# A change to a kernel

A Trainium2 kernel in raw Bass. Each change is traced through the code before it is run; then its result is given, and at the end why.

## The inputs

From the reference program:

~~~python
kernel_name = 'mk_adj_preln_d4_adj_r2_8f47ef'
~~~

The reference program's inputs, by name, type and shape:

~~~text
x: float32 [16, 512, 128]
adj: float32 [512, 512]
L0_gnn_W1: float32 [256, 128]
L0_gnn_b1: float32 [256]
L0_gnn_g1: float32 [256]
L0_gnn_be1: float32 [256]
L0_gnn_W2: float32 [128, 256]
L0_gnn_b2: float32 [128]
L0_gnn_g2: float32 [128]
L0_gnn_be2: float32 [128]
L1_gnn_Wg0: float32 [128, 128]
L1_gnn_bg0: float32 [128]
L1_gnn_Wg1: float32 [128, 128]
L1_gnn_bg1: float32 [128]
L1_gnn_Wih: float32 [4, 512, 128]
L1_gnn_Whh: float32 [4, 512, 128]
L1_gnn_bih: float32 [4, 512]
L1_gnn_bhh: float32 [4, 512]
L2_gnn_alpha_train: float32 [512]
L2_gnn_w: float32 [128, 128]
L2_gnn_d: float32 [128]
L2_gnn_fc_in_w: float32 [128, 128]
L2_gnn_fc_in_b: float32 [128]
L3_gnn_W1: float32 [128, 256]
L3_gnn_W2: float32 [256, 512]
L3_gnn_W3: float32 [512, 128]
~~~

## The kernel

This version passes the check below. Parts that the changes do not touch are left out, as marked.

~~~python
import numpy as np
def graph_stack_kernel(nc, d):
    import concourse.bass as bass
    from concourse import mybir
    from concourse.alu_op_type import AluOpType as ALU
    from contextlib import ExitStack, contextmanager
    from math import comb
# ... lines 8 to 20 stand in the diff
    DT = 1.0 / STEPS
    PAIRS = B // 2
    QUADS = B // 4
    I_, F_, G_, O_ = range(GATES)
    KB = 3
    KI = (STEPS + KB) // KB
    assert KB * KI == STEPS + 1
    rows = {}
    at = 0
    for name, n in (("bih", 4 * SKIPS), ("bhh", 4 * SKIPS), ("b1", C1), ("g1", C1), ("be1", C1), ("b2", 1),
                    ("g2", 1), ("be2", 1), ("bg1", 1), ("alpha", NT), ("d", 1), ("fcb", 1)):
# ... lines 32 to 37 stand in the diff
        nc.tensor.matmul(out, w[0], m[0], start=first, stop=False)
        nc.tensor.matmul(out, w[0], m[1], start=False, stop=False)
        return nc.tensor.matmul(out, w[1], m[0], start=False, stop=last)
    with ExitStack() as top:
        def sb(ctx, name, shape, dt=f32, side=None):
            return ctx.enter_context(nc.sbuf_tensor(name, shape, dt, side=side))
        def sb2(ctx, name, shape, side=None):
# ... lines 45 to 47 left out
        def sem(ctx, name):
            in_stage.append(nc.alloc_semaphore(name=name, num=windows[0][len(in_stage)]))
            return in_stage[-1]
# ... lines 51 to 57 left out
        bank = [top.enter_context(nc.psum_tensor(f"bank{i}", [P, 512], f32)) for i in range(8)]
        X = sb(top, "X", [P, B, NT, D])
        adj = sb(top, "adj", [P, NT, N])
        ident = sb(top, "ident", [P, P])
        ones = sb(top, "ones", [P, P])
        vec = sb(top, "vec", [P, NVEC])
        lstm_bias = sb(top, "lstm_bias", [P, 4 * SKIPS])
# ... lines 65 to 72 left out
        XN = [sb(top, f"XN{s}", [P, NT, D]) for s in range(2)]
        HN = [sb2(top, f"HN{s}", [P, NT, D]) for s in range(2)]
# ... lines 75 to 81 left out
        def wait_apart(eng, semaphore, value):
            eng.wait_ge(semaphore, value)
            for engine, passed in s_passed:
                if engine is eng:
                    eng.sem_inc(passed, 1)
# ... lines 87 to 97 left out
        def ln_stats(dve, ln, q, of=None):
# ... lines 99 to 123 left out
        def ln_apply(act, ln, s, q, of=None):
# ... lines 125 to 131 left out
        def ln_split(eng, ln, s, q, used=None, used_at=None):
            if used is not None:
                eng.wait_ge(used, used_at)
            wait_apart(eng, ln.xn_ready[s], q + 1)
            eng.tensor_copy(HN[s][0][:], XN[s][:]).then_inc(ln.hi_ready[s], 1)
            eng.wait_ge(ln.hi_ready[s], q + 1)
            eng.tensor_tensor(HN[s][1][:], XN[s][:], as_f32(HN[s][0][:]), ALU.subtract).then_inc(ln.ready[s], 1)
# ... lines 139 to 158 left out
        def ln_split_all(pool, ln, used, per=1):
# ... lines 160 to 171 left out
        def aggregate(out, h, matT):
            for m in range(NT):
# ... lines 174 to 189 stand in the diff
        Wg1 = sb2(l1, "Wg1", [P, D])
        l0 = l1.enter_context(ExitStack())
        W1T = sb2(l0, "W1T", [P, C1 * P])
        W2T = sb(l0, "W2T", [P, C1, D])
        H1 = sb(l0, "H1", [P, C1, B, N])
# ... lines 195 to 202 left out
        AhT = sb2(l0a, "AhT", [P, NT, N])
# ... lines 204 to 216 stand in the diff
            dstd = sb(c, "dstd", [P, NT])
            dinv2 = sb(c, "dinv2", [P, 2, NT])
            dinv = dinv2[:, 0]
            s_A = [sem(c, f"adj_rows_loaded_{t}") for t in range(NT)]
            s_x = [sem(c, f"x_loaded_{k}") for k in range(QUADS + 1)]
# ... lines 222 to 246 stand in the diff
            s_agg = sem(c, "l0_aggregated")
# ... lines 248 to 252 left out
            WARM = 24
# ... lines 254 to 281 stand in the diff
                nc.gpsimd.memset(ones[:], 1.0).then_inc(s_const, 1)
                nc.gpsimd.memset(eps_col[:], EPS).then_inc(s_const, 1)
# ... lines 284 to 304 stand in the diff
                with pool.Fori(0, PAIRS - 2) as q:
                    ln_split(pool, ln, 1, q + 1, s_agg, 2 * q + 2)
                    ln_split(pool, ln, 0, q + 2, s_agg, 2 * q + 3)
# ... lines 308 to 340 stand in the diff
                def pair(q, first, left):
                    for s in range(2):
                        b = 2 * q + s
                        pe.wait_ge(s_alo, b + 1)
                        for h in range(C1):
                            pe.wait_ge(s_h1, C1 * b + h + 1)
                            products(bank[2 + 2 * s + h][:], (W1T[0][:, h * P:(h + 1) * P], W1T[1][:, h * P:(h + 1) * P]),
# ... lines 348 to 389 stand in the diff
                def h1(q, s):
                    b = 2 * q + s
                    for h in range(C1):
                        wait_apart(act, s_w1, C1 * b + h + 1)
                        out = H1[:, h, bass.ds(b, 1)].rearrange("p a n -> p (a n)")
                        nc.scalar.activation(out, bank[2 + 2 * s + h][:], ACT.Identity, bias=col("b1", h)).then_inc(s_h1, 1)
                def pair(q, first, left):
# ... lines 397 to 406 left out
                    if left >= 3:
# ... lines 408 to 425 stand in the diff
                    nc.vector.scalar_tensor_tensor(out=deg[:, u:u + 1], in0=rowsum[:, u:u + 1], scalar=1.0, in1=bank[u][:, 0:1],
                                                   op0=ALU.add, op1=ALU.add).then_inc(s_deg, 1)
                dve.wait_ge(s_dstd, 1)
# ... lines 429 to 451 stand in the diff
                ln_rstd(dve, ln, 1)
                def agg_lo(q, s):
                    dve.wait_ge(s_ahi, 2 * q + s + 1)
                    nc.vector.tensor_tensor(AG[s][1][:], bank[s][:], as_f32(AG[s][0][:]), ALU.subtract).then_inc(s_alo, 1)
# ... lines 456 to 472 left out
                agg_lo(0, 0)
# ... lines 474 to 483 stand in the diff
                nc.vector.tensor_scalar(bias_g1[:], bank[6][:], col("bg1"), None, ALU.mult)
                dve.wait_ge(s_x[3], 16)
                dve.wait_ge(s_x[4], 16)
                all_pairs(dve, pair)
        l0a.close()
        with stage() as c:
            Y1 = [sb(c, f"Y1_{s}", [P, C1, N]) for s in range(4)]
            s_mv = sem(c, "bn1_mv_ready")
            s_std = sem(c, "bn1_std_ready")
            s_sc = sem(c, "bn1_scale_ready")
# ... lines 494 to 512 stand in the diff
                act.wait_ge(s_mv, 1)
                nc.scalar.activation(bn_std[:, 0:C1], bn[:, 0:C1, 1], ACT.Sqrt, bias=eps_col[:]).then_inc(s_std, 1)
                act.wait_ge(s_sc, 4)
                def bn1(b):
                    if b >= 4:
                        act.wait_ge(s_w2, b - 3)
# ... lines 519 to 531 stand in the diff
                    last = nc.vector.bn_aggr(bn[:, h], st1[:, h].rearrange("p b k -> p (b k)"))
                last.then_inc(s_mv, 1)
                dve.wait_ge(s_std, 1)
                nc.vector.reciprocal(bn_rstd[:, 0:C1], bn_std[:, 0:C1]).then_inc(s_sc, 1)
                dve.wait_ge(s_sc, 1)
                g, be = rows["g1"][0], rows["be1"][0]
                nc.vector.tensor_tensor(bn_scale[:, 0:C1], bn_rstd[:, 0:C1], vec[:, g:g + C1], ALU.mult).then_inc(s_sc, 1)
                dve.wait_ge(s_sc, 2)
                nc.vector.tensor_tensor(bn_shift[:, 0:C1], bn[:, 0:C1, 0], bn_scale[:, 0:C1], ALU.mult).then_inc(s_sc, 1)
                dve.wait_ge(s_sc, 3)
                nc.vector.tensor_tensor(bn_shift[:, 0:C1], vec[:, be:be + C1], bn_shift[:, 0:C1], ALU.subtract).then_inc(s_sc, 1)
                def out2(b):
                    dve.wait_ge(s_w2, b + 1)
# ... lines 545 to 567 stand in the diff
                    for h in range(C1):
# ... lines 569 to 576 stand in the diff
            s_std = sem(c, "bn2_std_ready")
            s_sc = sem(c, "bn2_scale_ready")
            s_y = sem(c, "bn2_applied")
            s_t = sem(c, "bn2_transposed")
            s_x = sem(c, "l0_x_added")
            ln = LN(c, "first_l1")
            block = c.enter_context(nc.Block())
            @block.scalar
            def _(act):
                act.wait_ge(s_mv, 1)
                nc.scalar.activation(bn_std[:, C1:C1 + 1], bn[:, C1, 1:2], ACT.Sqrt, bias=eps_col[:]).then_inc(s_std, 1)
                act.wait_ge(s_sc, 4)
                def normed(i):
                    for s in range(4):
                        b = 4 * i + s
                        wait_apart(act, s_t, b + 1)
                        nc.scalar.activation(Y2[s][:], H1[:, 0, bass.ds(b, 1)].rearrange("p a n -> p (a n)"), ACT.Identity,
                                             bias=bn_shift[:, C1:C1 + 1], scale=bn_scale[:, C1:C1 + 1]).then_inc(s_y, 1)
                with act.Fori(0, QUADS - 1) as i:
                    normed(i)
                ln_std(act, ln, 0)
                normed(QUADS - 1)
                ln_apply(act, ln, 0, 0)
                ln_apply(act, ln, 1, 0)
            @block.tensor
            def _(pe):
                pe.sem_inc(s_t, 4)
                with pe.Fori(0, QUADS) as i:
                    for s in range(4):
                        b = 4 * i + s
                        pe.wait_ge(s_y, b + 1)
                        pe.wait_ge(s_x, b + 1)
                        for t in range(NT):
                            last = nc.tensor.transpose(bank[s][:, t * P:(t + 1) * P], Y2[s][:, t * P:(t + 1) * P], ident[:])
                        last.then_inc(s_t, 1)
# ... lines 612 to 618 left out
                nc.vector.tensor_tensor(bn_scale[:, C1:C1 + 1], bn_rstd[:, C1:C1 + 1], col("g2"), ALU.mult).then_inc(s_sc, 1)
# ... lines 620 to 622 left out
                nc.vector.tensor_tensor(bn_shift[:, C1:C1 + 1], col("be2"), bn_shift[:, C1:C1 + 1], ALU.subtract).then_inc(s_sc, 1)
# ... lines 624 to 757 left out
            def _(pool):
                ln_split_all(pool, ln, s_a1)
                pool.wait_ge(s_alpha, 1)
                nc.gpsimd.tensor_scalar(alpha_half[:], alpha_half[:], 0.5 * DT, None, ALU.mult).then_inc(s_alpha, 1)
                pool.wait_ge(s_alpha, 2)
                nc.gpsimd.tensor_scalar(diag_col[:], alpha_half[:], -1.0, 1.0 - DT, ALU.mult, ALU.add).then_inc(s_alpha, 1)
                pool.wait_ge(s_alpha, 3)
                for t in range(NT):
                    nc.gpsimd.tensor_scalar(Pn[:, t], adj[:, t], alpha_half[:, t:t + 1], None, ALU.mult).then_inc(s_Pn, 1)
                    nc.gpsimd.tensor_scalar(Pdiag[:, t], ident[:], diag_col[:, t:t + 1], None, ALU.mult).then_inc(s_Pn, 1)
                for t in range(NT):
                    blk = Pn[:, t, t * P:(t + 1) * P]
                    pool.wait_ge(s_Pn, 2 * t + 2)
                    nc.gpsimd.tensor_tensor(blk, blk, Pdiag[:, t], ALU.add).then_inc(s_Pn, 1)
                for t in range(NT):
                    pool.wait_ge(s_Pn, 2 * NT + t + 1)
                    nc.gpsimd.tensor_copy(Pns[0][:, t], Pn[:, t]).then_inc(s_Pnhi, 1)
                for t in range(NT):
                    pool.wait_ge(s_Pnhi, t + 1)
                    nc.gpsimd.tensor_tensor(Pns[1][:, t], Pn[:, t], as_f32(Pns[0][:, t]), ALU.subtract)
# ... lines 778 to 876 left out
        def Q(i):
            return ident[:] if i == 0 else C[:, STEPS + 1 - i, 2]
# ... lines 879 to 881 left out
        def fill_bank(i):
# ... lines 883 to 895 stand in the diff
# ... lines 896 to 899 left out
            gate_g = [sb(c, f"lstm_gate_g_{s}", [P, N]) for s in range(2)]
# ... lines 901 to 906 left out
            s_x = [sem(c, f"lstm_x_split_{s}") for s in range(2)]
# ... lines 908 to 915 left out
            block = c.enter_context(nc.Block())
# ... lines 917 to 923 left out
            def _(pool):
                def split_x(w, i, t, s):
                    n = w.done(i, t)
                    hi, lo = (w.view(part) for part in slot(w, i, t, s))
# ... lines 928 to 970 left out
            def _(pe):
# ... lines 972 to 975 left out
                def chain_step(i):
# ... lines 977 to 981 left out
                    if i == 0:
                        last = nc.tensor.matmul(out[:, 2 * D:3 * D], wTd[:], wT[:], start=True, stop=True)
                    elif i < STEPS:
                        last = nc.tensor.matmul(out[:, 2 * D:3 * D], Q(i), Q(1), start=True, stop=True)
                    last.then_inc(s_chain, 1)
                def beside_p1(k):
# ... lines 988 to 999 stand in the diff
                def turn(w, i):
                    for n, (t, s) in enumerate(w.steps):
                        last_order = w.before.order(-1) if i == 0 and t == 0 and w.before else w.order(t - 1)
                        x = slot(w, i, t, s)
                        pe.wait_ge(s_x[s], w.done(i, t) + 1)
# ... lines 1005 to 1059 left out
            def _(dve):
# ... lines 1061 to 1100 left out
                def split_PT(u):
# ... lines 1102 to 1104 left out
                    nc.vector.tensor_tensor(PT[1][:, u], bank[1 + 4 * (u % 2)][:], as_f32(PT[0][:, u]), ALU.subtract).then_inc(s_PTlo, 1)
# ... lines 1106 to 1109 left out
                def beside_p1(k):
# ... lines 1111 to 1120 stand in the diff
                        nc.vector.tensor_reduce(p1[:], Pn[:], AX.X, ALU.add).then_inc(s_p1, 1)
                    elif k == 6 + STEPS:
# ... lines 1123 to 1126 left out
                nc.vector.tensor_scalar(fcb_all[:], ones[:], col("fcb"), None, ALU.mult)
# ... lines 1128 to 1136 left out
        def placed(name, shape, at, dt=f32r):
# ... lines 1138 to 1141 left out
        WqT = (WqT_hi, WqT_lo)
        W_raw, W_split, at = [], [], P2T_at
        for name, shape in (("W1s", [P, H3A * P]), ("W2s", [P, H3A, H3B * P]), ("W3s", [P, H3B, D])):
            hi, at = placed(name + "_hi", shape, at)
            W_raw.append(placed(name + "_raw", shape, at, f32)[0])
            lo, at = placed(name + "_lo", shape, at)
# ... lines 1148 to 1154 left out
        with stage() as c:
# ... lines 1156 to 1171 left out
            s_adj = sem(c, "adj_loaded_again")
# ... lines 1173 to 1179 stand in the diff
            s_yhi = sem(c, "l2_y_hi_ready")
            s_ylo = sem(c, "l2_y_lo_ready")
            s_w = sem(c, "l2_w_done")
# ... lines 1183 to 1192 left out
            block = c.enter_context(nc.Block())
# ... lines 1194 to 1196 left out
            def power(n):
# ... lines 1198 to 1208 stand in the diff
            def _(pe):
                def h_turn(b):
                    pe.wait_ge(s_hx, b - H_EARLY + 1)
                    for t in range(NT):
                        last = nc.tensor.transpose(h_bank(b)[:, t * P:(t + 1) * P], H[:, b, t * P:(t + 1) * P], ident[:])
# ... lines 1214 to 1256 left out
                def quad(g, more):
# ... lines 1258 to 1261 left out
                    w(2 * g + 1, 0)
# ... lines 1263 to 1275 stand in the diff
                            pe.wait_ge(s_t1, NT * g + t - 1)
                        apply_cube(t, Z).then_inc(s_r1, 1)
                    if more:
                        y(2 * g + 2, 1)
                    else:
                        pe.wait_ge(ln.ready[0], PAIRS + 2)
                        pe.wait_ge(s_Tlo, NT)
# ... lines 1283 to 1303 left out
            def _(act):
# ... lines 1305 to 1313 left out
                def quad(g, more):
# ... lines 1315 to 1325 left out
                    if more:
                        ln_std(act, ln, q + 3)
# ... lines 1328 to 1336 stand in the diff
                        act.wait_ge(s_w3, 48)
                        for raw, (hi, lo) in zip(W_raw, W_split):
                            nc.scalar.activation(hi[:], raw[:], ACT.Copy).then_inc(s_w3hi, 1)
                    if more:
# ... lines 1341 to 1360 left out
            def _(pool):
                def residual(g, j):
                    pool.wait_ge(s_we, 2 + NT * (4 * g + j) + NT)
                    nc.gpsimd.tensor_tensor(WF[:, 0, j].rearrange("p t f -> p (t f)"), WF[:, 0, j].rearrange("p t f -> p (t f)"),
                                            X[:, bass.ds(4 * g + j, 1)].rearrange("p a t f -> p (a t f)"), ALU.add).then_inc(s_wx, 1)
                def quad(g, more):
                    for h in range(2):
                        q = 2 * g + h
# ... lines 1369 to 1374 stand in the diff
                ln_split(pool, ln, 1, 0)
                ln_split(pool, ln, 0, 1, s_y, KB)
                pool.wait_ge(s_adj, 16)
                for t in range(NT):
# ... lines 1379 to 1384 stand in the diff
                    nc.gpsimd.tensor_tensor(lo[:], raw[:], as_f32(hi[:]), ALU.subtract)
            @block.vector
            def _(dve):
                def y_lo(q, s):
                    for k in range(KB):
                        dve.wait_ge(s_yhi, KB * (2 * q + s) + k + 1)
# ... lines 1391 to 1400 left out
                def quad(g, more):
# ... lines 1402 to 1418 left out
                    for t in range(NT):
# ... lines 1420 to 1428 stand in the diff
                        y_lo(2 * g + 2, 1)
                    dve.wait_ge(s_wx, 4 * g + 4)
                    for t in range(NT):
                        dve.wait_ge(s_r2, NT * g + t + 1)
                        nc.vector.tensor_tensor(X[:, bass.ds(4 * g, 4), t], bank[6 + t % 2][:].rearrange("p (b f) -> p b f", b=4),
                                                WF[:, 0, :, t], ALU.add).then_inc(s_xo, 1)
# ... lines 1435 to 1496 left out
        with stage() as c:
# ... lines 1498 to 1674 left out
            def _(pool):
                ln_split_all(pool, ln, s_u1)
# ... lines 1677 to 1740 left out
            @block.sync
            def _(sp):
# ... lines 1743 to 1762 stand in the diff
~~~

## The check

Each version is built for the chip and then run in the instruction-level simulator with its race detector on. The run must end, and the outputs must be finite and agree with the reference within bounds. A version can fail by a data race, a semaphore race, a deadlock, NaN or inf, wrong values, a read of memory that it has not written, or a refusal by the build. The simulator fills memory that was never written with NaN and refuses most reads of bytes that still belong to an earlier tile.

## Change 1, to the kernel above

~~~diff
--- before.py
+++ after.py
@@ -8,13 +8,12 @@
     ACT = mybir.ActivationFunctionType
     AX = mybir.AxisListType
     f32, f32r = mybir.dt.float32, mybir.dt.float32r
-    B, N, D = d["x"].shape
-    P = 128
-    NT = N // P
-    C1 = d["L0_gnn_W1"].shape[0] // P
-    H3A = d["L3_gnn_W1"].shape[1] // P
-    H3B = d["L3_gnn_W2"].shape[1] // P
-    SKIPS = d["L1_gnn_Wih"].shape[0]
+    P, B, NT, D = d["x"].shape
+    N = NT * P
+    C1 = d["L0_W1T"].shape[1] // P
+    H3A = d["L3_W1"].shape[1] // P
+    H3B = d["L3_W2"].shape[2] // P
+    SKIPS = d["L1_WihT"].shape[1]
     GATES = 4
     EPS = 1e-5
     STEPS = 8
@@ -32,6 +31,7 @@
         rows[name] = (at, n)
         at += n
     NVEC = at
+    assert d["vectors"].shape == (P, NVEC)
     def as_f32(ap):
         return ap.bitcast(f32)
     def products(out, w, m, first, last):
@@ -174,16 +174,18 @@
                 last = products(out, (h[0][:, m], h[1][:, m]), (matT[0][:, m], matT[1][:, m]), m == 0, m == NT - 1)
             return last
         lstm = top.enter_context(ExitStack())
-        w_n = sb(lstm, "w_n", [P, D])
+        wT = sb(lstm, "wT", [P, D])
         fc_n = sb(lstm, "fc_n", [P, D])
         WihT_at = nc.sbuf_base
         WihT = sb2(lstm, "WihT", [P, SKIPS, GATES * D])
         WhhT = sb2(lstm, "WhhT", [P, SKIPS - 1, GATES * D])
-        wih_raw = nc.alloc_sbuf_tensor_at("Wih_raw", [P, SKIPS, GATES, P], f32, offset=WihT_at + 4 * SKIPS * GATES * D)
-        whh_raw = nc.alloc_sbuf_tensor_at("Whh_raw", [P, SKIPS - 1, GATES, P], f32,
+        wih_raw = nc.alloc_sbuf_tensor_at("Wih_raw", [P, SKIPS, GATES * D], f32, offset=WihT_at + 4 * SKIPS * GATES * D)
+        whh_raw = nc.alloc_sbuf_tensor_at("Whh_raw", [P, SKIPS - 1, GATES * D], f32,
                                           offset=WihT_at + 4 * (3 * SKIPS - 1) * GATES * D)
         l1 = lstm.enter_context(ExitStack())
+        AT_at = nc.sbuf_base
         AT = sb2(l1, "AT", [P, NT, N])
+        AT_raw = nc.alloc_sbuf_tensor_at("AT_raw", [P, NT, N], f32, offset=AT_at + 4 * NT * N)
         bias_g0 = sb(l1, "bias_g0", [P, NT, D])
         bias_g1 = sb(l1, "bias_g1", [P, N])
         Wg0 = sb(l1, "Wg0_hi_lo", [P, 2, D], f32r)
@@ -204,13 +206,10 @@
         with stage() as c:
             AG = [sb2(c, f"AG{s}", [P, N]) for s in range(2)]
             As = H1[:, 0, 0:NT]
-            vrows = sb(c, "vrows", [NVEC, P])
+            w1n = sb(c, "w1n", [P, C1 * P])
+            wgn = sb(c, "wgn", [P, 2, D])
             bg0_row = sb(c, "bg0_row", [1, D])
-            w1n = sb(c, "w1n", [P, C1, D])
-            w2n = sb(c, "w2n", [P, C1 * P])
-            wgn = sb(c, "wgn", [P, 2, D])
             A_offdiag = sb(c, "A_offdiag", [P, NT, P])
-            diag_add = sb(c, "diag_add", [P, P])
             rowsum = sb(c, "rowsum", [P, NT])
             rowsum_diag = sb(c, "rowsum_diag", [P, NT, P])
             deg = sb(c, "deg", [P, NT])
@@ -222,25 +221,22 @@
             s_vec = sem(c, "vectors_loaded")
             s_w1n = sem(c, "W1_loaded")
             s_w = sem(c, "small_weights_loaded")
-            s_lw = sem(c, "lstm_and_diffusion_weights_loaded")
+            s_lw = sem(c, "later_matrices_loaded")
             s_const = sem(c, "constants_set")
             s_off = sem(c, "diagonal_removed")
             s_row = sem(c, "row_sums_ready")
+            s_loop = sem(c, "self_loops_added")
             s_col = sem(c, "column_sums_ready")
             s_deg = sem(c, "degree_ready")
             s_dstd = sem(c, "degree_root_ready")
             s_dinv = sem(c, "degree_inverse_root_ready")
             s_rows = sem(c, "rows_scaled")
-            s_diag = sem(c, "scaled_diagonal_added")
             s_AhT = sem(c, "scaled_adj_transposed")
             s_Ahhi = sem(c, "AhT_hi_ready")
             s_Ahlo = sem(c, "AhT_lo_ready")
-            s_tr = sem(c, "weights_transposed")
-            s_whi = sem(c, "weight_hi_ready")
-            s_wlo = sem(c, "weight_lo_ready")
-            s_vecT = sem(c, "vectors_transposed")
-            s_vecs = sem(c, "vector_columns_ready")
-            s_wg = sem(c, "gcn_weights_hi_ready")
+            s_whi = sem(c, "weights_hi_ready")
+            s_wlo = sem(c, "W1_lo_ready")
+            s_half = sem(c, "first_batch_half_hi_ready")
             s_rd = sem(c, "row_sum_diagonals_ready")
             s_bc = sem(c, "broadcasts_ready")
             ln = LN(c, "l0", by=dinv2)
@@ -254,28 +250,24 @@
             block = c.enter_context(nc.Block())
             @block.sync
             def _(sp):
+                def load_x(k, b, n):
+                    sp.dma_start(X[:, b:b + n], d["x"][:, b:b + n]).then_inc(s_x[k], 16)
                 for t in range(NT):
-                    sp.dma_start(adj[:, t], d["adj"][t * P:(t + 1) * P, :]).then_inc(s_A[t], 16)
-                def load_x(k, b, n):
-                    sp.dma_start(X[:, b:b + n], d["x"][b:b + n].rearrange("b (t p) f -> p b t f", p=P)).then_inc(s_x[k], 16)
+                    sp.dma_start(As[:, t], d["adj"][:, t]).then_inc(s_A[t], 16)
                 load_x(0, 0, 2)
-                srcs = {"bih": d["L1_gnn_bih"], "bhh": d["L1_gnn_bhh"]}
-                for name in ("bih", "bhh"):
-                    a, n = rows[name]
-                    sp.dma_start(vrows[a:a + n, :], srcs[name].rearrange("l (g p) -> (l g) p", p=P)).then_inc(s_vec, 16)
-                for name, key in (("b1", "L0_gnn_b1"), ("g1", "L0_gnn_g1"), ("be1", "L0_gnn_be1"), ("b2", "L0_gnn_b2"),
-                                  ("g2", "L0_gnn_g2"), ("be2", "L0_gnn_be2"), ("bg1", "L1_gnn_bg1"),
-                                  ("alpha", "L2_gnn_alpha_train"), ("d", "L2_gnn_d"), ("fcb", "L2_gnn_fc_in_b")):
-                    a, n = rows[name]
-                    sp.dma_start(vrows[a:a + n, :], d[key].rearrange("(r p) -> r p", p=P)).then_inc(s_vec, 16)
                 load_x(1, 2, 2)
+                sp.dma_start(W2T[:], d["L0_W2T"]).then_inc(s_w, 16)
+                sp.dma_start(wgn[:], d["L1_Wg"]).then_inc(s_w, 16)
+                sp.dma_start(bg0_row[:], d["L1_bg0"]).then_inc(s_w, 16)
                 for q in range(1, QUADS):
                     load_x(1 + q, 4 * q, 4)
-                sp.dma_start(wih_raw[:], d["L1_gnn_Wih"].rearrange("l (g p) k -> p l g k", p=P)).then_inc(s_lw, 16)
-                sp.dma_start(whh_raw[:], d["L1_gnn_Whh"][1:SKIPS].rearrange("l (g p) k -> p l g k", p=P)).then_inc(s_lw, 16)
-                sp.dma_start(w_n[:], d["L2_gnn_w"]).then_inc(s_lw, 16)
-                sp.dma_start(fc_n[:], d["L2_gnn_fc_in_w"]).then_inc(s_lw, 16)
-                sp.wait_ge(s_lw, 64)
+                sp.dma_start(AT_raw[:], d["adjT"]).then_inc(s_lw, 16)
+                sp.dma_start(wih_raw[:], d["L1_WihT"]).then_inc(s_lw, 16)
+                sp.dma_start(whh_raw[:], d["L1_WhhT"][:, 1:SKIPS]).then_inc(s_lw, 16)
+                sp.dma_start(adj[:], d["adj"]).then_inc(s_lw, 16)
+                sp.dma_start(wT[:], d["L2_wT"]).then_inc(s_lw, 16)
+                sp.dma_start(fc_n[:], d["L2_fc"]).then_inc(s_lw, 16)
+                sp.wait_ge(s_lw, 96)
             @block.gpsimd
             def _(pool):
                 nc.gpsimd.memset(ident[:], 0.0).then_inc(s_const, 1)
@@ -284,21 +276,29 @@
                 pool.wait_ge(s_const, 3)
                 nc.gpsimd.affine_select(out=ident[:], in_=ident[:], compare_op=ALU.not_equal, fill=1.0, base=0,
                                         pattern=[[-1, P]], channel_multiplier=1).then_inc(s_const, 1)
+                def diagonal_block(t):
+                    return As[:, t, t * P:(t + 1) * P]
+                def self_loops(t):
+                    pool.wait_ge(s_off, t + 1)
+                    pool.wait_ge(s_row, t + 1)
+                    nc.gpsimd.tensor_tensor(diagonal_block(t), diagonal_block(t), ident[:], ALU.add).then_inc(s_loop, 1)
                 for t in range(NT):
                     pool.wait_ge(s_A[t], 16)
-                    nc.gpsimd.affine_select(out=A_offdiag[:, t], in_=adj[:, t, t * P:(t + 1) * P], compare_op=ALU.not_equal, fill=0.0,
+                    nc.gpsimd.affine_select(out=A_offdiag[:, t], in_=diagonal_block(t), compare_op=ALU.not_equal, fill=0.0,
                                             base=0, pattern=[[-1, P]], channel_multiplier=1).then_inc(s_off, 1)
-                t = NT - 1
-                pool.wait_ge(s_dinv, 2)
-                nc.gpsimd.tensor_scalar(diag_add[:], ident[:], dinv[:, t:t + 1], None, ALU.mult).then_inc(s_rd, 1)
-                nc.gpsimd.tensor_scalar(As[:, t], adj[:, t], dinv[:, t:t + 1], None, ALU.mult).then_inc(s_rd, 1)
-                pool.wait_ge(s_rd, 2)
-                blk = As[:, t, t * P:(t + 1) * P]
-                nc.gpsimd.tensor_tensor(blk, blk, diag_add[:], ALU.add).then_inc(s_diag, 1)
-                ln_split(nc.gpsimd, ln, 0, 0)
+                    if t > 0:
+                        self_loops(t - 1)
+                self_loops(NT - 1)
+                pool.wait_ge(s_whi, 1)
+                nc.gpsimd.tensor_tensor(W1T[1][:], w1n[:], as_f32(W1T[0][:]), ALU.subtract).then_inc(s_wlo, 1)
+                half = slice(0, NT // 2)
+                wait_apart(pool, ln.xn_ready[0], 1)
+                nc.gpsimd.tensor_copy(HN[0][0][:, half], XN[0][:, half]).then_inc(s_half, 1)
+                pool.wait_ge(s_half, 1)
+                nc.gpsimd.tensor_tensor(HN[0][1][:, half], XN[0][:, half], as_f32(HN[0][0][:, half]), ALU.subtract).then_inc(s_half, 1)
                 for t in range(NT):
                     nc.gpsimd.tensor_scalar(rowsum_diag[:, t], ident[:], rowsum[:, t:t + 1], None, ALU.mult).then_inc(s_rd, 1)
-                pool.wait_ge(s_wg, 2)
+                pool.wait_ge(s_whi, 3)
                 nc.gpsimd.tensor_tensor(Wg0[:, 1], wgn[:, 0], as_f32(Wg0[:, 0]), ALU.subtract)
                 nc.gpsimd.tensor_tensor(Wg1[1][:], wgn[:, 1], as_f32(Wg1[0][:]), ALU.subtract)
                 ln_split(pool, ln, 0, 1, s_agg, 1)
@@ -308,33 +308,27 @@
                 ln_split(pool, ln, 1, PAIRS - 1, s_agg, 2 * PAIRS - 2)
             @block.tensor
             def _(pe):
+                def keep_running(n):
+                    for _ in range(n):
+                        nc.tensor.transpose(bank[7][:, 0:P], ident[:], ident[:])
                 pe.wait_ge(s_const, 4)
-                for n in range(WARM):
-                    nc.tensor.transpose(bank[7][:, 0:P], ident[:], ident[:])
+                keep_running(WARM)
                 for t in range(NT):
                     pe.wait_ge(s_A[t], 16)
                     pe.wait_ge(s_off, t + 1)
                     for u in range(NT):
-                        rows_t = A_offdiag[:, t] if u == t else adj[:, t, u * P:(u + 1) * P]
+                        rows_t = A_offdiag[:, t] if u == t else As[:, t, u * P:(u + 1) * P]
                         last = nc.tensor.matmul(bank[u][:, 0:1], rows_t, ones[:, 0:1], start=(t == 0), stop=(t == NT - 1))
                         if t == NT - 1:
                             last.then_inc(s_col, 1)
-                pe.wait_ge(s_w1n, 16)
-                for i in range(C1):
-                    last = nc.tensor.transpose(bank[4][:, i * P:(i + 1) * P], w1n[:, i], ident[:])
-                last.then_inc(s_tr, 1)
+                keep_running(8)
                 pe.wait_ge(s_deg, NT)
-                pe.wait_ge(s_diag, NT)
+                pe.wait_ge(s_rows, NT)
                 for u in range(NT):
                     for t in range(NT):
                         last = nc.tensor.transpose(bank[u][:, t * P:(t + 1) * P], As[:, t, u * P:(u + 1) * P], ident[:])
                     last.then_inc(s_AhT, 1)
-                pe.wait_ge(s_w, 64)
-                for i in range(C1):
-                    last = nc.tensor.transpose(bank[5][:, i * P:(i + 1) * P], w2n[:, i * P:(i + 1) * P], ident[:])
-                last.then_inc(s_tr, 1)
-                pe.wait_ge(s_vec, 16 * 12)
-                nc.tensor.transpose(bank[6][:, 0:NVEC], vrows[:], ident[0:NVEC, 0:NVEC]).then_inc(s_vecT, 1)
+                keep_running(12)
                 def agg(q, s):
                     pe.wait_ge(ln.ready[s], q + 2)
                     aggregate(bank[s][:], HN[s], AhT).then_inc(s_agg, 1)
@@ -348,42 +342,48 @@
                                      (AG[s][0][:], AG[s][1][:]), True, True).then_inc(s_w1, 1)
                         if left:
                             agg(q + 1, s)
+                pe.wait_ge(s_half, 2)
                 pe.wait_ge(ln.ready[0], 2)
-                pe.wait_ge(s_Ahlo, NT)
-                agg(0, 0)
+                for m in range(NT):
+                    pe.wait_ge(s_Ahlo, m + 1)
+                    last = products(bank[0][:], (HN[0][0][:, m], HN[0][1][:, m]), (AhT[0][:, m], AhT[1][:, m]), m == 0, m == NT - 1)
+                last.then_inc(s_agg, 1)
                 agg(0, 1)
-                pe.wait_ge(s_rd, 2 + NT)
+                pe.wait_ge(s_rd, NT)
+                pe.wait_ge(s_w, 48)
                 nc.tensor.matmul(bank[7][:, 0:D], ones[0:1, :], bg0_row[:], start=True, stop=True)
-                pe.wait_ge(s_vecs, 1)
                 for t in range(NT):
                     last = nc.tensor.matmul(bank[6][:, t * P:(t + 1) * P], ones[:], rowsum_diag[:, t], start=True, stop=True)
                 last.then_inc(s_bc, 1)
-                pe.wait_ge(s_wlo, 2)
+                pe.wait_ge(s_wlo, 1)
                 all_pairs(pe, pair)
             @block.scalar
             def _(act):
-                act.dma_start(w1n[:], d["L0_gnn_W1"].rearrange("(c p) k -> p c k", p=P)).then_inc(s_w1n, 16)
-                act.dma_start(w2n[:], d["L0_gnn_W2"]).then_inc(s_w, 16)
-                act.dma_start(wgn[:, 0], d["L1_gnn_Wg0"]).then_inc(s_w, 16)
-                act.dma_start(wgn[:, 1], d["L1_gnn_Wg1"]).then_inc(s_w, 16)
-                act.dma_start(bg0_row[:], d["L1_gnn_bg0"].rearrange("(a n) -> a n", a=1)).then_inc(s_w, 16)
+                act.dma_start(w1n[:], d["L0_W1T"]).then_inc(s_w1n, 16)
+                act.dma_start(vec[:], d["vectors"]).then_inc(s_vec, 16)
                 act.wait_ge(s_const, 4)
                 nc.scalar.activation(bn_std[:, 0:1], eps_col[:], ACT.Sqrt)
+                act.wait_ge(s_w1n, 16)
+                nc.scalar.activation(W1T[0][:], w1n[:], ACT.Copy).then_inc(s_whi, 1)
                 act.wait_ge(s_deg, NT)
                 nc.scalar.activation(dstd[:], deg[:], ACT.Sqrt).then_inc(s_dstd, 1)
-                act.wait_ge(s_tr, 1)
-                nc.scalar.activation(W1T[0][:], bank[4][:, 0:C1 * P], ACT.Copy).then_inc(s_whi, 1)
-                for u in range(NT):
+                act.wait_ge(s_dinv, 1)
+                for t in range(2, NT):
+                    act.wait_ge(s_loop, t + 1)
+                    nc.scalar.activation(As[:, t], As[:, t], ACT.Identity, scale=dinv[:, t:t + 1]).then_inc(s_rows, 1)
+                def AhT_hi(u):
                     act.wait_ge(s_AhT, u + 1)
                     nc.scalar.activation(AhT[0][:, u], bank[u][:], ACT.Copy).then_inc(s_Ahhi, 1)
+                AhT_hi(0)
                 ln_std(act, ln, 0)
+                AhT_hi(1)
+                AhT_hi(2)
+                AhT_hi(3)
                 ln_apply(act, ln, 0, 0)
                 ln_apply(act, ln, 1, 0)
-                act.wait_ge(s_tr, 2)
-                nc.scalar.activation(W2T[:].rearrange("p c d -> p (c d)"), bank[5][:, 0:C1 * P], ACT.Copy).then_inc(s_whi, 1)
-                act.wait_ge(s_w, 64)
-                nc.scalar.activation(Wg0[:, 0], wgn[:, 0], ACT.Copy).then_inc(s_wg, 1)
-                nc.scalar.activation(Wg1[0][:], wgn[:, 1], ACT.Copy).then_inc(s_wg, 1)
+                act.wait_ge(s_w, 48)
+                nc.scalar.activation(Wg0[:, 0], wgn[:, 0], ACT.Copy).then_inc(s_whi, 1)
+                nc.scalar.activation(Wg1[0][:], wgn[:, 1], ACT.Copy).then_inc(s_whi, 1)
                 def agg_hi(q, s):
                     act.wait_ge(s_agg, 2 * q + s + 1)
                     nc.scalar.activation(AG[s][0][:], bank[s][:], ACT.Copy).then_inc(s_ahi, 1)
@@ -408,18 +408,19 @@
                         ln_std(act, ln, q + 3)
                 act.sem_inc(s_h1, FREE)
                 ln_std(act, ln, 1)
+                act.wait_ge(s_half, 2)
                 ln_apply(act, ln, 0, 1)
                 agg_hi(0, 0)
                 ln_apply(act, ln, 1, 1)
                 agg_hi(0, 1)
                 ln_std(act, ln, 2)
-                act.wait_ge(s_vecs, 1)
+                act.wait_ge(s_vec, 16)
                 all_pairs(act, pair)
             @block.vector
             def _(dve):
                 for t in range(NT):
                     dve.wait_ge(s_A[t], 16)
-                    nc.vector.tensor_reduce(rowsum[:, t:t + 1], adj[:, t], AX.X, ALU.add).then_inc(s_row, 1)
+                    nc.vector.tensor_reduce(rowsum[:, t:t + 1], As[:, t], AX.X, ALU.add).then_inc(s_row, 1)
                 dve.wait_ge(s_row, NT)
                 for u in range(NT):
                     dve.wait_ge(s_col, u + 1)
@@ -429,23 +430,20 @@
                 for s in range(2):
                     nc.vector.reciprocal(dinv2[:, s], dstd[:]).then_inc(s_dinv, 1)
                 dve.wait_ge(s_dinv, 2)
-                for t in range(NT - 1):
-                    nc.vector.tensor_scalar(As[:, t], adj[:, t], dinv[:, t:t + 1], None, ALU.mult).then_inc(s_rows, 1)
-                for t in range(NT - 1):
-                    dve.wait_ge(s_rows, t + 1)
-                    blk = As[:, t, t * P:(t + 1) * P]
-                    nc.vector.scalar_tensor_tensor(out=blk, in0=ident[:], scalar=dinv[:, t:t + 1], in1=blk,
-                                                   op0=ALU.mult, op1=ALU.add).then_inc(s_diag, 1)
+                for t in range(2):
+                    dve.wait_ge(s_loop, t + 1)
+                    nc.vector.tensor_scalar(As[:, t], As[:, t], dinv[:, t:t + 1], None, ALU.mult).then_inc(s_rows, 1)
                 dve.wait_ge(s_x[0], 16)
                 ln_first_stats(dve, ln)
-                dve.wait_ge(s_whi, 1)
-                nc.vector.tensor_tensor(W1T[1][:], bank[4][:, 0:C1 * P], as_f32(W1T[0][:]), ALU.subtract).then_inc(s_wlo, 1)
                 ln_rstd(dve, ln, 0)
                 for u in range(NT):
                     dve.wait_ge(s_Ahhi, u + 1)
                     nc.vector.tensor_tensor(AhT[1][:, u], bank[u][:], as_f32(AhT[0][:, u]), ALU.subtract).then_inc(s_Ahlo, 1)
-                dve.wait_ge(s_vecT, 1)
-                nc.vector.tensor_copy(vec[:], bank[6][:, 0:NVEC]).then_inc(s_vecs, 1)
+                half = slice(NT // 2, NT)
+                dve.wait_ge(ln.xn_ready[0], 1)
+                nc.vector.tensor_copy(HN[0][0][:, half], XN[0][:, half]).then_inc(ln.hi_ready[0], 1)
+                dve.wait_ge(ln.hi_ready[0], 1)
+                nc.vector.tensor_tensor(HN[0][1][:, half], XN[0][:, half], as_f32(HN[0][0][:, half]), ALU.subtract).then_inc(ln.ready[0], 1)
                 ln_split(nc.vector, ln, 1, 0)
                 dve.wait_ge(s_x[1], 16)
                 ln_stats(dve, ln, 1)
@@ -474,10 +472,9 @@
                 dve.wait_ge(s_x[2], 16)
                 ln_stats(dve, ln, 2)
                 agg_lo(0, 1)
-                dve.wait_ge(s_whi, 2)
-                dve.wait_ge(s_vecs, 1)
+                dve.wait_ge(s_vec, 16)
                 a, b = rows["bih"][0], rows["bhh"][0]
-                nc.vector.tensor_tensor(lstm_bias[:], vec[:, a:a + 4 * SKIPS], vec[:, b:b + 4 * SKIPS], ALU.add).then_inc(s_wlo, 1)
+                nc.vector.tensor_tensor(lstm_bias[:], vec[:, a:a + 4 * SKIPS], vec[:, b:b + 4 * SKIPS], ALU.add)
                 dve.wait_ge(s_bc, 1)
                 for t in range(NT):
                     nc.vector.tensor_scalar(bias_g0[:, t], bank[7][:, 0:D], rowsum[:, t:t + 1], None, ALU.mult)
@@ -494,19 +491,10 @@
             s_y = sem(c, "bn1_applied")
             s_w2 = sem(c, "w2_done")
             s_o = sem(c, "out2_ready")
-            s_jt = sem(c, "matrix_transposed")
             s_jhi = sem(c, "matrix_hi_ready")
-            s_jlo = sem(c, "matrix_lo_ready")
-            JOBS = 2 * SKIPS - 1 + NT
-            def job_bank(k):
-                return bank[4 + k % 4]
-            def job(k):
-                if k < SKIPS:
-                    return [wih_raw[:, k, g] for g in range(GATES)], WihT[0][:, k], WihT[1][:, k]
-                if k < 2 * SKIPS - 1:
-                    return [whh_raw[:, k - SKIPS, g] for g in range(GATES)], WhhT[0][:, k - SKIPS], WhhT[1][:, k - SKIPS]
-                u = k - (2 * SKIPS - 1)
-                return [adj[:, t, u * P:(u + 1) * P] for t in range(NT)], AT[0][:, u], AT[1][:, u]
+            jobs = [(AT_raw[:, u], AT[0][:, u], AT[1][:, u]) for u in range(NT)]
+            jobs += [(wih_raw[:, k], WihT[0][:, k], WihT[1][:, k]) for k in range(SKIPS)]
+            jobs += [(whh_raw[:, k], WhhT[0][:, k], WhhT[1][:, k]) for k in range(SKIPS - 1)]
             block = c.enter_context(nc.Block())
             @block.scalar
             def _(act):
@@ -519,13 +507,14 @@
                     for h in range(C1):
                         nc.scalar.activation(Y1[b % 4][:, h], H1[:, h, b], ACT.Relu,
                                              bias=bn_shift[:, h:h + 1], scale=bn_scale[:, h:h + 1]).then_inc(s_y, 1)
-                def job_hi(k):
-                    act.wait_ge(s_jt, k + 1)
-                    nc.scalar.activation(job(k)[1], job_bank(k)[:], ACT.Copy).then_inc(s_jhi, 1)
                 for b in range(B):
                     bn1(b)
-                    if 2 <= b < 2 + JOBS:
-                        job_hi(b - 2)
+            @block.gpsimd
+            def _(pool):
+                for k, (raw, hi, lo) in enumerate(jobs):
+                    nc.gpsimd.tensor_copy(hi, raw).then_inc(s_jhi, 1)
+                    pool.wait_ge(s_jhi, k + 1)
+                    nc.gpsimd.tensor_tensor(lo, raw, as_f32(hi), ALU.subtract)
             @block.vector
             def _(dve):
                 for h in range(C1):
@@ -545,23 +534,10 @@
                     nc.vector.tensor_scalar(H1[:, 0, b], bank[b % 4][:], col("b2"), None, ALU.add).then_inc(s_o, 1)
                     dve.wait_ge(s_o, b + 1)
                     nc.vector.bn_stats(st2[:, b], H1[:, 0, b])
-                def job_lo(k):
-                    dve.wait_ge(s_jhi, k + 1)
-                    nc.vector.tensor_tensor(job(k)[2], job_bank(k)[:], as_f32(job(k)[1]), ALU.subtract).then_inc(s_jlo, 1)
                 for b in range(B):
-                    if 1 <= b < 1 + JOBS:
-                        job_lo(b - 1)
                     out2(b)
             @block.tensor
             def _(pe):
-                def transposes(k):
-                    if k >= 4:
-                        pe.wait_ge(s_jlo, k - 3)
-                    for i, tile in enumerate(job(k)[0]):
-                        last = nc.tensor.transpose(job_bank(k)[:, i * P:(i + 1) * P], tile, ident[:])
-                    last.then_inc(s_jt, 1)
-                for k in range(4):
-                    transposes(k)
                 for b in range(B):
                     if b >= 4:
                         pe.wait_ge(s_o, b - 3)
@@ -569,8 +545,6 @@
                         pe.wait_ge(s_y, C1 * b + h + 1)
                         last = nc.tensor.matmul(bank[b % 4][:], W2T[:, h], Y1[b % 4][:, h], start=(h == 0), stop=(h == C1 - 1))
                     last.then_inc(s_w2, 1)
-                    if 2 <= b < JOBS - 2:
-                        transposes(b + 2)
         with stage() as c:
             Y2 = [sb(c, f"Y2_{s}", [P, N]) for s in range(4)]
             s_mv = sem(c, "bn2_mv_ready")
@@ -883,13 +857,11 @@
             return bank[5 if i % 2 == 0 else 1]
         with stage() as c:
             d_col = sb(c, "d_col", [P, 1])
-            wT = sb(c, "wT", [P, D])
             wTd = sb(c, "wTd", [P, D])
             fcb_all = sb(c, "fcb_all", [P, P])
             s_PT = sem(c, "P_transposed")
             s_PThi = sem(c, "PT_hi_ready")
             s_PTlo = sem(c, "PT_lo_ready")
-            s_wt = sem(c, "l2_w_transposed")
             s_wts = sem(c, "l2_w_columns_ready")
             s_chain = sem(c, "Q_step_multiplied")
             s_Q = sem(c, "Q_step_copied")
@@ -988,12 +960,9 @@
                     if k < 2:
                         pe.wait_ge(s_PTlo, k + 1)
                         transpose_P(2 + k)
-                    elif k == 2:
-                        pe.wait_ge(s_PTlo, 3)
-                        nc.tensor.transpose(bank[1][:, 0:D], w_n[:], ident[:]).then_inc(s_wt, 1)
                     elif k == 4:
                         pe.wait_ge(s_PTlo, NT)
-                        pe.wait_ge(s_wts, 3)
+                        pe.wait_ge(s_wts, 2)
                         chain_step(0)
                     elif 5 <= k <= 4 + STEPS:
                         chain_step(k - 4)
@@ -1111,10 +1080,8 @@
                     if k < 2:
                         split_PT(2 + k)
                     elif k == 3:
-                        dve.wait_ge(s_wt, 1)
                         dve.wait_ge(s_wts, 1)
-                        nc.vector.tensor_copy(wT[:], bank[1][:, 0:D]).then_inc(s_wts, 1)
-                        nc.vector.tensor_scalar(wTd[:], bank[1][:, 0:D], d_col[:], DT, ALU.mult, ALU.mult).then_inc(s_wts, 1)
+                        nc.vector.tensor_scalar(wTd[:], wT[:], d_col[:], DT, ALU.mult, ALU.mult).then_inc(s_wts, 1)
                     elif 4 <= k <= 4 + STEPS:
                         chain_copy(k - 4)
                     elif k == 5 + STEPS:
@@ -1173,7 +1140,6 @@
             s_w3 = sem(c, "l3_weights_loaded")
             s_w3hi = sem(c, "l3_weights_hi_ready")
             s_sq = sem(c, "l3_adj_squared")
-            s_T = sem(c, "l3_matrix_transposed")
             s_Thi = sem(c, "l3_matrix_hi_ready")
             s_Tlo = sem(c, "l3_matrix_lo_ready")
             s_y = sem(c, "l2_y_done")
@@ -1198,11 +1164,11 @@
                 return (P2T, n) if n < NT else (P3T, n - NT)
             @block.sync
             def _(sp):
-                sp.dma_start(adj[:], d["adj"].rearrange("(t p) n -> p t n", p=P)).then_inc(s_adj, 16)
+                sp.dma_start(adj[:], d["adjT"]).then_inc(s_adj, 16)
                 sp.wait_ge(s_y, KB * B)
-                sp.dma_start(W_raw[0][:], d["L3_gnn_W1"]).then_inc(s_w3, 16)
-                sp.dma_start(W_raw[1][:], d["L3_gnn_W2"].rearrange("(t p) n -> p t n", p=P)).then_inc(s_w3, 16)
-                sp.dma_start(W_raw[2][:], d["L3_gnn_W3"].rearrange("(t p) n -> p t n", p=P)).then_inc(s_w3, 16)
+                sp.dma_start(W_raw[0][:], d["L3_W1"]).then_inc(s_w3, 16)
+                sp.dma_start(W_raw[1][:], d["L3_W2"]).then_inc(s_w3, 16)
+                sp.dma_start(W_raw[2][:], d["L3_W3"]).then_inc(s_w3, 16)
                 sp.wait_ge(s_adj, 16)
                 sp.wait_ge(s_w3, 48)
             @block.tensor
@@ -1263,13 +1229,6 @@
                     w(2 * g + 1, 1)
                     if more:
                         y(2 * g + 2, 0)
-                    else:
-                        pe.wait_ge(s_sq, NT)
-                        pe.wait_ge(s_ylo, KB * B)
-                        for u in range(NT):
-                            for t in range(NT):
-                                last = nc.tensor.transpose(bank[u][:, t * P:(t + 1) * P], adj[:, t, u * P:(u + 1) * P], ident[:])
-                            last.then_inc(s_T, 1)
                     pe.wait_ge(s_z, 4 * g + 4)
                     for t in range(NT):
                         if t >= 2:
@@ -1328,9 +1287,6 @@
                         y_hi(q + 2, 0)
                         ln_apply(act, ln, 0, q + 3)
                     for t in range(NT):
-                        if not more:
-                            act.wait_ge(s_T, t + 1)
-                            nc.scalar.activation(WqT[0][:, t], bank[t][:], ACT.Copy).then_inc(s_Thi, 1)
                         act.wait_ge(s_t1, NT * g + t + 1)
                         nc.scalar.activation(Z1[0][:, :, t], WF[:, 1, :, t], ACT.Copy).then_inc(s_z1hi, 1)
                     if not more:
@@ -1369,6 +1325,12 @@
                         ln_split(pool, ln, 1, q + 1, s_y, KB * (2 * q + 2))
                         if h == 0 or more:
                             ln_split(pool, ln, 0, q + 2, s_y, KB * (2 * q + 3))
+                        else:
+                            pool.wait_ge(s_y, KB * B)
+                            for t in range(NT):
+                                nc.gpsimd.tensor_copy(WqT[0][:, t], adj[:, t]).then_inc(s_Thi, 1)
+                                pool.wait_ge(s_Thi, t + 1)
+                                nc.gpsimd.tensor_tensor(WqT[1][:, t], adj[:, t], as_f32(WqT[0][:, t]), ALU.subtract).then_inc(s_Tlo, 1)
                         residual(g, 2 * h)
                         residual(g, 2 * h + 1)
                 ln_split(pool, ln, 0, 0)
@@ -1379,6 +1341,7 @@
                     nc.gpsimd.tensor_tensor(adj[:, t], adj[:, t], adj[:, t], ALU.mult).then_inc(s_sq, 1)
                 with pool.Fori(0, QUADS - 1) as g:
                     quad(g, True)
+                pool.wait_ge(s_sq, NT)
                 quad(QUADS - 1, False)
                 for k, (raw, (hi, lo)) in enumerate(zip(W_raw, W_split)):
                     pool.wait_ge(s_w3hi, k + 1)
@@ -1420,9 +1383,6 @@
                         dve.wait_ge(s_r1, NT * g + t + 1)
                         nc.vector.tensor_tensor(WF[:, 1, :, t], bank[6 + t % 2][:].rearrange("p (b f) -> p b f", b=4), WF[:, 1, :, t],
                                                 ALU.add).then_inc(s_t1, 1)
-                        if not more:
-                            dve.wait_ge(s_Thi, t + 1)
-                            nc.vector.tensor_tensor(WqT[1][:, t], bank[t][:], as_f32(WqT[0][:, t]), ALU.subtract).then_inc(s_Tlo, 1)
                         dve.wait_ge(s_z1hi, NT * g + t + 1)
                         nc.vector.tensor_tensor(Z1[1][:, :, t], WF[:, 1, :, t], as_f32(Z1[0][:, :, t]), ALU.subtract).then_inc(s_z1, 1)
                     if more:
@@ -1743,20 +1703,45 @@
                 with sp.Fori(0, QUADS) as g:
                     for t in range(NT):
                         sp.wait_ge(s_fo, 1 + NT * g + t + 1)
-                        sp.dma_start(d["out"][bass.ds(4 * g, 4), t * P:(t + 1) * P, :].rearrange("b p f -> p b f"),
-                                     X[:, bass.ds(4 * g, 4), t]).then_inc(s_out, 16)
+                        sp.dma_start(d["out"][:, t, bass.ds(4 * g, 4)], X[:, bass.ds(4 * g, 4), t]).then_inc(s_out, 16)
                 sp.wait_ge(s_out, 16 * NT * QUADS)
+def laid_out(v):
+    P = 128
+    def tiles(a):
+        return a.reshape(-1, P, a.shape[1]).transpose(1, 0, 2)
+    B, N, D = v["x"].shape
+    vectors = [v[name].reshape(-1, P) for name in (
+        "L1_gnn_bih", "L1_gnn_bhh", "L0_gnn_b1", "L0_gnn_g1", "L0_gnn_be1", "L0_gnn_b2", "L0_gnn_g2", "L0_gnn_be2",
+        "L1_gnn_bg1", "L2_gnn_alpha_train", "L2_gnn_d", "L2_gnn_fc_in_b")]
+    return {
+        "x": v["x"].reshape(B, N // P, P, D).transpose(2, 0, 1, 3),
+        "adj": tiles(v["adj"]),
+        "adjT": tiles(v["adj"].T),
+        "vectors": np.concatenate(vectors).T,
+        "L0_W1T": v["L0_gnn_W1"].T,
+        "L0_W2T": tiles(v["L0_gnn_W2"].T),
+        "L1_Wg": np.stack([v["L1_gnn_Wg0"], v["L1_gnn_Wg1"]], axis=1),
+        "L1_bg0": v["L1_gnn_bg0"].reshape(1, -1),
+        "L1_WihT": v["L1_gnn_Wih"].transpose(2, 0, 1),
+        "L1_WhhT": v["L1_gnn_Whh"].transpose(2, 0, 1),
+        "L2_wT": v["L2_gnn_w"].T,
+        "L2_fc": v["L2_gnn_fc_in_w"],
+        "L3_W1": v["L3_gnn_W1"],
+        "L3_W2": tiles(v["L3_gnn_W2"]),
+        "L3_W3": tiles(v["L3_gnn_W3"]),
+    }
 def kernel(**inputs):
     import concourse.bacc as bacc
     from concourse import mybir
     from concourse.bass_utils import run_bass_kernel_spmd
     nc = bacc.Bacc("TRN2", target_bir_lowering=False, num_devices=1)
+    B, N, D = inputs["x"].shape
     arrays, aps = {}, {}
-    for name, a in inputs.items():
+    for name, a in laid_out({name: np.asarray(a) for name, a in inputs.items()}).items():
         a = np.ascontiguousarray(a)
         arrays[name + "_dram"] = a
         aps[name] = nc.dram_tensor(name + "_dram", a.shape, mybir.dt.from_np(a.dtype), kind="ExternalInput").ap()
-    aps["out"] = nc.dram_tensor("out_dram", inputs["x"].shape, mybir.dt.float32, kind="ExternalOutput").ap()
+    aps["out"] = nc.dram_tensor("out_dram", (128, N // 128, B, D), mybir.dt.float32, kind="ExternalOutput").ap()
     graph_stack_kernel(nc, aps)
     r = run_bass_kernel_spmd(nc, [arrays], core_ids=[0])
-    return r.results[0]["out_dram"]
+    return np.ascontiguousarray(r.results[0]["out_dram"].transpose(2, 1, 0, 3).reshape(B, N, D))
~~~

### Trace

1. Hunks in order.
- Shapes are now read from pre-arranged arrays, and NVEC is asserted.
- `wT` replaces `w_n`. `AT_raw` aliases the second half of `AT`. The raw LSTM tensors become 3-D.
- Layer 0 setup: `vrows`, `w2n`, `diag_add` and the transpose semaphores `s_tr` and `s_vecT` go; `s_loop`, `s_half` arrive.
- Sync DMAs: adj goes into `As` (part of H1), then x, W2T, wgn, bg0, and six under `s_lw`.
- Pool: self loops, W1 lo, first half of `HN[0]`. PE: no weight transposes; `keep_running` on bank 7. ACT and DVE share the row scaling.
- bn1 stage: Pool does the `jobs` splits.
- LSTM stage: the transpose of w goes; `s_wts` ends at 2.
- Layer 2 end: `adjT` is loaded and squared, and Pool writes `WqT`; `s_T` goes.
- Output layout, `laid_out` and `kernel` change.

2. Layouts. `tiles(a)` gives [p, t, n] = a[tP+p, n]. Old `AT[p,u,tP+j]` was adj[tP+j, uP+p], which is `tiles(adj.T)`. `W1T` was [k, iP+p], now `W1.T`. `W2T` [P, C1, D] is `tiles(W2.T)`. `transpose(2, 0, 1)` gives [k, l, gP+p], as the old per-gate transposes did. The vector list follows the `rows` order, and `.T` gives (P, NVEC). The output transpose (2,1,0,3) turns [P,NT,B,D] into [B,NT,P,D]. These close by shape.

3. Can the self loop corrupt a sum? Pool adds `ident` to `diagonal_block(t)` after `s_off` t+1 and `s_row` t+1, so the affine_select and the DVE row sum have finished with that block. PE reads `A_offdiag[:, t] if u == t else As[...]`, never the diagonal block. `deg` adds rowsum, 1.0 and the column sum as before. Closed.

4. In-place row scaling. DVE scales t=0,1 and ACT scales t=2,3. Could PE still be reading `As` for column sums? DVE waited `s_col` u+1 for all u before `s_deg`; `dinv` follows `s_deg` and `s_dstd`, and ACT waits `s_deg` NT and `s_dinv` 1. Each waits `s_loop` t+1. `dinv` is `dinv2[:, 0]`, written by the first reciprocal, so 1 suffices. `s_rows` takes 2+2, and PE waits for all 4, so no subset can meet it. `dinv*(A+I)` equals the former two-step sum. The [P,1] scale on `ACT.Identity` matches the form that bn2 uses.

5. `As` lies in H1. ACT's first `h1` writes wait on `s_w1`, which PE posts after the AhT transposes that last read `As`. The TensorE page of the Trainium skill says matmuls start and complete in program order, so that increment covers them. Closed.

6. Start order, four engines. PE's AhT transposes need `s_rows` 4. ACT reaches its two after W1's hi copy, which only needs `s_w1n`; DVE reaches its two before the LN statistics. ACT then does AhT_hi(0), `ln_std`, AhT_hi(1..3), `ln_apply`; DVE does statistics, `ln_rstd`, the four lo parts, then the split. PE needs nothing in between except `s_half` 2 and `ready[0]` 2. Pool reaches `s_half` after `s_whi` 1 and `xn_ready`. No cycle appears.

7. The split of pair 0 is done by two engines. DVE's half raises `hi_ready[0]` and `ready[0]`, Pool's half `s_half`. `agg(0, 0)` used threshold `q + 2` = 2, while one split gives a single increment; the starting extra 1 is in lines left out, and the old first split added one as well, so the count is unchanged. PE waits both halves. XN[0] reuse: ACT adds `act.wait_ge(s_half, 2)` before `ln_apply(act, ln, 0, 1)`; DVE's half was covered by the same `ready` count as before. HN[0] reuse: Pool's next split waits `s_agg` 1. Pool's next `hi_ready` wait is 2, reached after DVE's 1, because `s_agg` 1 follows `ready[0]` 2. Closed.

8. Bank 0 in the unrolled aggregate: for m=0 PE waits `s_Ahlo` 1, posted when DVE has read bank 0 and, through `s_Ahhi` 1, ACT has too. Later m only add to bank 0 and read `AhT[:, m]` after its own lo. `agg(0, 1)` on bank 1 follows `s_Ahlo` 4. The extra `keep_running` writes touch bank 7, which DVE reads only after `s_bc`; PE issues them earlier. No collision.

9. Counts. `s_w` has three DMAs and waits of 48; `s_lw` has six and 96. `s_rd` is now NT. `s_whi` is W1, Wg0, Wg1 = 3, and Pool waits 1 then 3. `s_wlo` is 1 and reaches PE after hi and lo. `vec` is waited on `s_vec` 16 by ACT before `h1` and by DVE before `lstm_bias`; bias_g1 follows on DVE.

10. `AT_raw` sits at `AT_at + 4 * NT * N`: one [P,NT,N] fp32 half past AT's start, the same construction as `wih_raw`, so it falls on `AT[1]`. `jobs` first copies hi, waits `s_jhi` k+1, then writes lo = raw − hi over the same elements of raw. Each element is read and written in place by one instruction, and hi occupies the other half. The DMA ended at `sp.wait_ge(s_lw, 96)`. The stage's other engines do not touch these bytes.

11. LSTM stage: `wT` arrives with `s_lw`. `wTd` is written after `s_wts` 1, its increment makes 2, and PE waits 2. The removed bank 1 transpose waited `s_PTlo` 3; chain_step(0) still waits `s_PTlo` NT. Consistent.

12. Layer 2 end. Does Pool's wait `s_y` KB*B deadlock before `residual(g, 2)`? At q = PAIRS−1 the preceding `ln_split(pool, ln, 1, q + 1, s_y, KB * (2 * q + 2))` already waits KB*B, so nothing new is demanded. Squares are waited by `s_sq` NT. Pool posts `s_Tlo` four times, PE's later wait NT.

13. PE lost its explicit `s_ylo` wait. Is a bank reused early? The transposes into banks 0–3 went with it. The code after `s_Tlo` stands in lines left out, but it follows the `t >= 2` waits on `s_t1`, which DVE posts in the same quad. DVE's y_lo for the quad feeds w and z before that, and the PSUM page of the Trainium skill gives VectorE a strict FIFO. Hence those reads precede.

14. Where `WqT` is placed is left out. Its old writes came after `s_T`, behind w(2g+1, 1); the new ones come after all of y. If its bytes belong to a matrix that y alone reads, the wait covers them; the printed lines show no other reader.

15. Forecast: no fault found in the printed lines. The riskiest new access is Pool's write of `WqT`, held by `pool.wait_ge(s_y, KB * B)`; next is the two-engine split, held by `act.wait_ge(s_half, 2)`. Passing is expected, with leftover doubt about the placement of `WqT`.

Verdict before the run: it passes the check (chance of passing: 82 in 100).

### Result

The version passed the check. It also gave the right result on a Trainium2 chip.

## Why change 1 passed

A near version failed with a data race:

~~~text
RaceCondition: Single-core race (core 0)
WRITE(XN0) without proper synchronization with prior op READ(XN0) which is Pool instruction #20, but this WRITE is only synchronized with Pool instructions through #17.
Prior Instruction I-109 :  PL TensorTensor wait:S[first_batch_half_hi_ready]>=1 out=[dt.float32r@HN0_lo_set:[[512, 128], [1, 256]]] in=[dt.float32@XN0_set:[[512, 128], [1, 256]], dt.float32@HN0_hi_set:[[512, 128], [1, 256]]] op=AluOpType.subtract  update:S[first_batch_half_hi_ready]++1
[cut]
~~~

From that version to this one:

~~~diff
--- before.py
+++ after.py
@@ -409,4 +409,5 @@
                 act.sem_inc(s_h1, FREE)
                 ln_std(act, ln, 1)
+                act.wait_ge(s_half, 2)
                 ln_apply(act, ln, 0, 1)
                 agg_hi(0, 0)
~~~

The split of pair 0 is now shared. Pool writes the first half of `HN[0]` from `XN[0][:, half]` and raises only `s_half`; DVE does the other half and raises `ln.hi_ready[0]` and `ln.ready[0]`. So a count of 2 on `ln.ready[0]` says nothing about Pool's half any more. ACT refills `XN[0]` in `ln_apply(act, ln, 0, 1)`, and `act.wait_ge(s_half, 2)` just before it is what orders that write after Pool's last read.

The near version lacks exactly that line. Its message names the pair's buffer: a write of `XN0` against the read by Pool instruction #20, the subtract that does `update:S[first_batch_half_hi_ready]++1`, while the write was "only synchronized with Pool instructions through #17". That subtract is the second increment of `s_half`, so a wait for 2 covers it. The writer is not named in what is printed; likely it is that `ln_apply`, since the added wait cured the race.

The rule is in the code and the message: a write by another engine must wait, directly or through other engines' waits, until the earlier read is complete, for example on a semaphore that the earlier reader itself raises. Before the change, Pool's `ln_split(nc.gpsimd, ln, 0, 0)` covered the whole tile and raised `ln.ready[0]`.

The version also gave the right result on the chip; the near version on a chip is not run.

The trace in hindsight. The forecast was right. Step 7 decided it: it names `act.wait_ge(s_half, 2)` as the guard on `XN[0]`. Step 15 ranks the `WqT` write above it, though the near version shows the split to be the tighter place.

Step 4 is loosely worded: "DVE waited `s_col` u+1 for all u before `s_deg`" — the wait stands inside the loop, so the first `s_deg` increment needs only `s_col` 1. The full `s_deg` NT, which ACT waits for, does follow all four, so its conclusion stands. Step 6 leaves out a wait: before the first aggregate PE also needs `pe.wait_ge(s_Ahlo, m + 1)`, as step 8 says. DVE posts `s_Ahlo` before its half of the split, so no cycle follows.

Steps 7, 13 and 14 lean on left-out lines: the starting count of `ready`, the use of banks 0–3, the placement of `WqT`. The pass settles these for the simulator, and the chip run gave a right result.

To carry over. When a tile's split is divided between two engines with separate semaphores, check that the next writer of the source tile waits for the last read of each engine, not only the semaphore that used to cover the whole tile.
